# A change to a kernel

A Trainium2 kernel in raw Bass. Each change is traced through the code before it is run; then its result is given, and at the end why.

## The inputs

From the reference program:

~~~python
kernel_name = 'mk_prb_d1_jaxref_r8_fd708a'
_drawn_inputs = setup_inputs
def setup_inputs(seed: int=0):
    np.random.seed(seed)
    _w = jnp.asarray
    def _L0_attn_setup():
        import jax, jax.numpy as jnp
        import numpy as np
        N_HEADS = 16
        LOCAL_WINDOW = 64
        ROPE_BASE = 10000.0
        def _rotate_half(x):
            x1 = x[..., 0::2]
            x2 = x[..., 1::2]
            return jnp.stack((-x2, x1), axis=-1).reshape(x.shape)
        def _rope_cache(T, hd, dtype):
            half = hd // 2
            inv_freq = 1.0 / ROPE_BASE ** (jnp.arange(half, dtype=dtype) / half)
            t = jnp.arange(T, dtype=dtype)
            freqs = t[:, None] * inv_freq[None, :]
            cos = jnp.repeat(jnp.cos(freqs), 2, axis=-1)
            sin = jnp.repeat(jnp.sin(freqs), 2, axis=-1)
            return (cos, sin)
        key = jax.random.key(seed)
        k1, k2, k3, k4 = jax.random.split(key, 4)
        B, T, C = (2, 256, 128)
        x = jax.random.normal(k1, (B, T, C), dtype=jnp.float32)
        Wqkv = jax.random.normal(k2, (3 * C, C), dtype=jnp.float32) * 0.02
        Wproj = jax.random.normal(k3, (C, C), dtype=jnp.float32) * 0.02
        bproj = jax.random.normal(k4, (C,), dtype=jnp.float32) * 0.02
        return {'x': x, 'Wqkv': Wqkv, 'Wproj': Wproj, 'bproj': bproj}
    _L0_attn_in = _L0_attn_setup()
    def _L0_ffn_setup():
        import jax, jax.numpy as jnp
        import numpy as np
        NUM_EXPERTS = 8
        TOP_K = 2
        D = 128
        H = 4 * D
        B, S = (4, 256)
        key = jax.random.key(seed)
        ks = jax.random.split(key, 8)
        s = 0.02
        return {'x': jax.random.normal(ks[0], (B, S, D), dtype=jnp.float32), 'gate_w': jax.random.normal(ks[1], (NUM_EXPERTS, D), dtype=jnp.float32) * s, 'gate_b': jnp.zeros((NUM_EXPERTS,), dtype=jnp.float32), 'w1': jax.random.normal(ks[2], (NUM_EXPERTS, D, H), dtype=jnp.float32) * s, 'b1': jnp.zeros((NUM_EXPERTS, H), dtype=jnp.float32), 'w2': jax.random.normal(ks[3], (NUM_EXPERTS, H, D), dtype=jnp.float32) * s, 'b2': jnp.zeros((NUM_EXPERTS, D), dtype=jnp.float32)}
    _L0_ffn_in = _L0_ffn_setup()
    _d = {'L0_attn_x': _L0_attn_in['x'], 'L0_attn_Wqkv': _L0_attn_in['Wqkv'], 'L0_attn_Wproj': _L0_attn_in['Wproj'], 'L0_attn_bproj': _L0_attn_in['bproj'], 'L0_ffn_gate_w': _L0_ffn_in['gate_w'], 'L0_ffn_gate_b': _L0_ffn_in['gate_b'], 'L0_ffn_w1': _L0_ffn_in['w1'], 'L0_ffn_b1': _L0_ffn_in['b1'], 'L0_ffn_w2': _L0_ffn_in['w2'], 'L0_ffn_b2': _L0_ffn_in['b2']}
    _x0 = _d['L0_attn_x']
    _d['L0_attn_x'] = jax.random.normal(jax.random.fold_in(jax.random.key(seed), 1), (32, 256, 128), dtype=_x0.dtype)
    del _x0
    return _d
def setup_inputs(seed=0):
    import zlib
    import numpy as np
    out = dict(_drawn_inputs(seed))
    spreads = {'L0_ffn_gate_b': (0.0, 0.1), 'L0_ffn_b1': (0.0, 0.48), 'L0_ffn_b2': (0.0, 0.1)}
    factors = {'L0_attn_Wqkv': 6.39, 'L0_attn_Wproj': 6.27, 'L0_attn_bproj': 2.773}
    for name, (base, spread) in spreads.items():
        noise = np.random.default_rng([zlib.crc32(name.encode()), seed]).standard_normal(out[name].shape)
        drawn = base * np.exp(spread * noise) if base else spread * noise
        out[name] = jnp.asarray(drawn.astype(out[name].dtype))
    for name, factor in factors.items():
        out[name] = (out[name] * factor).astype(out[name].dtype)
    return out
~~~

## The kernel

This version passes the check below. Parts that the changes do not touch are left out, as marked.

~~~python
import concourse.bass as bass
from concourse import mybir
from contextlib import ExitStack
ENGINES = ("tensor", "vector", "scalar", "gpsimd", "sync")
class Queues:
    def __init__(self, sems):
        self.sems = sems
        self.count = {name: 0 for name in sems}
        self.lists = {e: [] for e in ENGINES}
        self.waited = {e: {} for e in ENGINES}
    def wait(self, eng, *marks):
        for mark in marks:
            if mark is None:
                continue
            name, value = mark
            if self.waited[eng].get(name, 0) < value:
                self.waited[eng][name] = value
                self.lists[eng].append(("wait", name, value))
    def put(self, eng, fn, *marks, inc=True):
        self.wait(eng, *marks)
        if not inc:
            self.lists[eng].append(("run", fn, None, 0))
            return None
        self.count[eng] += 1
        self.lists[eng].append(("run", fn, eng, 1))
        return (eng, self.count[eng])
    def dma(self, eng, sem, fn, *marks):
        self.wait(eng, *marks)
        self.count[sem] += 16
        self.lists[eng].append(("run", fn, sem, 16))
        return (sem, self.count[sem])
    def emit(self, name, eng):
        for what, *rest in self.lists[name]:
            if what == "wait":
                eng.wait_ge(self.sems[rest[0]], rest[1])
            else:
                fn, sem, n = rest
# ... lines 38 to 40 left out
def attention_moe_kernel(nc, x, wqkv, wproj, bproj, gate_w, gate_b, w1, b1, w2, b2, cf, cb, out):
# ... lines 42 to 44 left out
    ALU = mybir.AluOpType
    ACT = mybir.ActivationFunctionType
    AX = mybir.AxisListType
    P = 128
    NT = 64
    NB = 32
    NE = 8
    SL = 256
    NS = 64 + 7
    F = 512
    NEG = -3.0e38
    EPS = 1e-5
    SCALE = 8.0 ** -0.5
    NV = 6
    GRP = 8
    Dst = [nc.dram_tensor(f"stack_{i}", (2, 6, P, 256), bf16).ap() for i in range(3)]
    Xs = nc.dram_tensor("slots_x", (NS * SL, P), f32).ap()
    Ys = nc.dram_tensor("slots_y", (NS * SL, P), f32).ap()
    ctx = ExitStack()
    with ctx:
        def sb(name, shape, dt=f32):
            return ctx.enter_context(nc.sbuf_tensor(name, shape, dt))
        xr = sb("xr", [P, NT, P])
        xn = sb("xn", [P, NT, P])
        xnT = sb("xnT", [P, NT * P])
        wq_s = sb("wq_s", [P, 384])
        wp_s = sb("wp_s", [P, P])
        gw_s = sb("gw_s", [P, NE])
        bp_s = sb("bp_s", [P, P])
        gb_s = sb("gb_s", [P, NE])
        cf_s = sb("cf_s", [P, 128 + 1024 + 8 + NS])
        cb_s = sb("cb_s", [P, 7 * 128], bf16)
        identf = cf_s[:, 0:128]
# ... lines 78 to 81 left out
        identb = cb_s[:, 0:128]
# ... lines 83 to 86 left out
        bst = sb("bst", [P, 2, 6])
        mv = sb("mv", [P, NT, 2])
        nw = sb("nw", [P, 3, GRP])
        rs = sb("rs", [P, NT])
        ra = sb("ra", [P, 2, 256])
        rb = sb("rb", [P, 2, 256])
        rc = sb("rc", [P, 2, 256])
        sp = sb("sp", [P, 2, 2, 3, 256], bf16)
        r1 = sb("r1", [P, 2, 512])
        Qs = sb("Qs", [P, 3, 8 * 256], bf16)
        Ks = sb("Ks", [P, 3, 8 * 256], bf16)
        V = sb("V", [P, NV, 3, 16, 9])
        mx = sb("mx", [P, 2, 16])
        mr = sb("mr", [P, 2, 16])
        ms = sb("ms", [P, 2, 48], bf16)
        mT = sb("mT", [48, 2, P], bf16)
        PT = sb("PT", [P, 2, 1024])
# ... lines 104 to 107 left out
        w1b = sb("w1b", [P, 2, F])
        w2b = sb("w2b", [P, 2, F])
        b1b = sb("b1b", [P, 2, 4])
        b2b = sb("b2b", [P, 2, P])
        xs = sb("xs", [P, 3, 2, P])
        xsT = sb("xsT", [P, 2, SL])
        hb = sb("hb", [P, 2, 4, SL])
        yb = sb("yb", [P, 2, 2, P])
        G = sb("G", [P, NT * NE])
        t1, t2 = w1b[:, 0, :], w1b[:, 1, :]
        tot, inc_ = w2b[:, 0, :], w2b[:, 1, :]
        zer = hb[:, 0, :, :].rearrange("p a b -> p (a b)")
        oh1 = hb[:, 1, 0:2, :].rearrange("p a b -> p (a b)")
        oh2 = hb[:, 1, 2:4, :].rearrange("p a b -> p (a b)")
        Mb = sb("Mb", [P, NT * NE], bf16)
        m1 = sb("m1", [P, NT])
# ... lines 124 to 128 left out
        pos = sb("pos", [P, 2, NT], i32)
        c8 = sb("c8", [P, 6, NE])
        ones8 = sb("ones8", [P, NT])
        te = sb("te", [P, 2, NS])
# ... lines 133 to 136 left out
        ps = ctx.enter_context(nc.psum_tensor("ps", [P, 8, 512], f32))
        names = list(ENGINES[:4]) + ["d_c", "d_xr"] + [f"d_x{g}" for g in range(NT // GRP)] \
            + ["d_z", "d_sc0", "d_sc1"] \
            + [f"d_w{i}" for i in range(3)] + [f"d_r{i}" for i in range(3)] + [f"d_m{i}" for i in range(2)] \
            + [f"d_e{i}" for i in range(3)] + [f"d_ew{i}" for i in range(2)] + [f"d_ey{i}" for i in range(2)] \
            + [f"d_g{i}" for i in range(2)] + [f"d_o{i}" for i in range(2)]
        sems = {n: ctx.enter_context(nc.semaphore("s_" + n)) for n in names}
        Q = Queues(sems)
        block = ctx.enter_context(nc.Block())
        bank = {b: [] for b in range(8)}
        def mm(o, l, r, start=True, stop=True, marks=(), inc=False):
            return Q.put("tensor", lambda e: e.matmul(o, l, r, start=start, stop=stop, skip_group_check=True),
                         *marks, inc=inc)
        def tr(o, i, ident, marks=(), inc=False):
            return Q.put("tensor", lambda e: e.transpose(o, i, ident), *marks, inc=inc)
        def act(o, i, f, marks=(), **kw):
            return Q.put("scalar", lambda e: e.activation(o, i, f, **kw), *marks)
        def tt(eng, o, a, b, op, *marks):
            return Q.put(eng, lambda e: e.tensor_tensor(o, a, b, op), *marks)
        def ts(eng, o, a, s1, s2, op0, op1, *marks):
            return Q.put(eng, lambda e: e.tensor_scalar(o, a, s1, s2, op0, op1), *marks)
        def ts1(eng, o, a, s1, op0, *marks):
            return Q.put(eng, lambda e: e.tensor_scalar(o, a, s1, None, op0), *marks)
        def stt(eng, o, a, s, b, op0, op1, *marks):
            return Q.put(eng, lambda e: e.scalar_tensor_tensor(out=o, in0=a, scalar=s, in1=b, op0=op0, op1=op1),
                         *marks)
        def cp(eng, o, i, *marks):
            return Q.put(eng, lambda e: e.tensor_copy(o, i), *marks)
        d_c = None
# ... lines 166 to 173 left out
        d_b = Q.put("scalar", lambda e: e.activation(cb_s[:], cb_f, ACT.Copy), d_c)
        k0 = Q.put("vector", lambda e: e.memset(zer[:], 0.0))
        vset = Q.put("gpsimd", lambda e: e.memset(V[:].rearrange("p a b h d -> p (a b h) d")[:, :, 8:9], 1.0))
        bank[4] = [Q.put("vector", lambda e: e.memset(ps[:, 4, :], 0.0))]
# ... lines 178 to 180 left out
        d_z = None
        NZ = NS * SL // 1024
# ... lines 183 to 186 left out
        if rem:
            d_z = Q.dma("sync", "d_z", lambda e: e.dma_start(
                Xs[NZ * 1024:NS * SL, :].rearrange("(p j) c -> p (j c)", p=P), zer[:, 0:rem]), k0)
        xn_done, xr_done, xT_done = {}, {}, {}
        gate_done = None
        stat = {}
        for g in range(NT // GRP):
            us = range(g * GRP, (g + 1) * GRP)
            agg = None
            for u in us:
                a = Q.put("vector", lambda e, u=u: e.bn_stats(bst[:, u % 2, :], xr[:, u, :]),
                          d_x[g], stat.get(u - 2))
                agg = stat[u] = Q.put("vector", lambda e, u=u: e.bn_aggr(mv[:, u, :], bst[:, u % 2, :]), a)
            u0 = g * GRP
            var = mv[:, u0:u0 + GRP, 1]
            y, a_, b_ = nw[:, 0, :], nw[:, 1, :], rs[:, u0:u0 + GRP]
            k = ts1("vector", a_, var, EPS, ALU.add, agg)
            k = ts1("vector", y.bitcast(i32), a_.bitcast(i32), 1, ALU.logical_shift_right, k)
            k = ts("vector", b_.bitcast(i32), y.bitcast(i32), -1.0, float(0x5f3759df), ALU.mult, ALU.add, k)
            for it in range(4):
                k = tt("vector", y, b_, b_, ALU.mult, k)
                k = tt("vector", y, y, a_, ALU.mult, k)
                k = ts("vector", y, y, -0.5, 1.5, ALU.mult, ALU.add, k)
                k = tt("vector", b_, b_, y, ALU.mult, k)
            for u in us:
                eng = "vector" if u % 2 else "gpsimd"
                xn_done[u] = ts(eng, xn[:, u, :], xr[:, u, :], mv[:, u, 0:1], rs[:, u:u + 1],
                                ALU.subtract, ALU.mult, k)
            for u in us:
                xr_done[u] = tt("gpsimd", xr[:, u, :], xr[:, u, :], bp_s[:], ALU.add, xn_done[u], d_c)
            for q in range(GRP // 4):
                b = (g * (GRP // 4) + q) % 4
                for j in range(4):
                    u = u0 + 4 * q + j
                    k = tr(ps[:, b, j * P:(j + 1) * P], xn[:, u, :], identf, [xn_done[u], d_c, *bank[b]], inc=(j == 3))
                uu = u0 + 4 * q
                e = act(xnT[:, uu * P:(uu + 4) * P], ps[:, b, :], ACT.Copy, [k])
                bank[b] = [e]
                for j in range(4):
                    u = uu + j
                    xT_done[u] = e
                    gate_done = mm(ps[:, 4, u * NE:(u + 1) * NE], xnT[:, u * P:(u + 1) * P], gw_s[:],
                                   marks=[e, *bank[4]], inc=True)
        def b64(ap):
            return ap.unsqueeze(1).broadcast_to((P, NT, NE))
        def b8(ap):
            return ap.unsqueeze(2).broadcast_to((P, NT, NE))
        def v3(t):
            return t[:].rearrange("p (t e) -> p t e", e=NE)
        def route():
            nonlocal_bank = []
            k = Q.put("vector", lambda e: e.tensor_tensor(v3(G), ps[:, 4, :].rearrange("p (t e) -> p t e", e=NE),
                                                          b64(gb_s[:]), ALU.add), gate_done, d_c)
            bank[4] = [k]
            io = ts1("vector", c8[:, 5, :], iota8, -8.0, ALU.add)
            def pick(src, mtop, oh, k):
                k = Q.put("vector", lambda e: e.reduce_max(mtop[:], v3(src), AX.X), k)
                mk = k
                k = tt("vector", v3(t1), v3(src), b8(mtop[:]), ALU.is_equal, k)
# ... lines 246 to 283 left out
            for ex in range(1, NE - 1):
                k = stt("vector", te[:, ex % 2, :], starts, c8[:, 4, ex:ex + 1], te[:, (ex - 1) % 2, :],
                        ALU.is_ge, ALU.add, k)
            kte = cp("vector", tei[:], te[:, (NE - 2) % 2, :], k)
            return kpos, kp, kte
        kpos, kp, kte = route()
        nsc = [0, 0]
        def scatter(u, n):
            i = (2 * u + n) % 2
            nsc[i] += 1
            return Q.dma("gpsimd", f"d_sc{i}", lambda e: e.indirect_dma_start(
                out=Xs, out_offset=bass.IndirectOffsetOnAxis(ap=pos[:, n, u:u + 1], axis=0),
                in_=xn[:, u, :], in_offset=None), kpos, d_z, xn_done[u])
        rope_done, qk_done, split_done, stw, stk, vdone = {}, {}, {}, {}, {}, {}
        mT_done, mload, exp_done, pv_done, st_done, red_done, os_done = {}, {}, {}, {}, {}, {}, {}
        msp, mx_done, att_done, s_done, trq = {}, {}, {}, {}, {}
        rbd, r1d, mrd, rcp, ysd, yTd, ph = {}, {}, {}, {}, {}, {}, {}
        def qkv(u):
            b, t = divmod(u, 2)
            c0 = u * P
            k = mm(ps[:, 5, 0:384], xnT[:, c0:c0 + P], wq_s[:], marks=[xT_done[u], d_c, *bank[5]], inc=(t == 0))
            if t == 1:
                k = mm(ps[:, 5, 384:512], xnT[:, c0 - 64:c0 + 64], wq_s[:, 256:384], inc=True)
            s = u % 2
            qk = ps[:, 5, 0:256].rearrange("p (a i r h) -> p a i r h", a=2, i=4, r=2)
            a = tt("vector", ra[:, s, :], ps[:, 5, 0:256], cosT[:, t, :], ALU.mult, k, rope_done.get(u - 2))
            bo = rb[:, s, :].rearrange("p (a r h) -> p a r h", a=8, r=2)
            so = sinT[:, t, :].rearrange("p (a r h) -> p a r h", a=8, r=2)
            qs = ps[:, 5, 0:256].rearrange("p (a r h) -> p a r h", a=8, r=2)
            b0 = tt("vector", bo[:, :, 0, :], qs[:, :, 1, :], so[:, :, 0, :], ALU.mult)
            b1_ = tt("vector", bo[:, :, 1, :], qs[:, :, 0, :], so[:, :, 1, :], ALU.mult)
            vb = b % NV
            if t == 0:
                v = act(V[:, vb, 0, :, 0:8], ps[:, 5, 256:384].rearrange("p (h d) -> p h d", d=8), ACT.Copy,
                        [k, vset, pv_done.get((2 * (b - NV) + 1, 1)), b1_])
            else:
                v = act(V[:, vb, 1:3, :, 0:8], ps[:, 5, 256:512].rearrange("p (a h d) -> p a h d", a=2, d=8),
                        ACT.Copy, [k, vset, b1_])
            vdone[u] = v
            bank[5] = [b1_, v]
            rope_done[u] = tt("gpsimd", rc[:, s, :], ra[:, s, :], rb[:, s, :], ALU.add, b1_, trq.get(u - 2))
            rbd[u] = b1_
        def qkt(b):
            for t in range(2):
# ... lines 328 to 338 left out
            bank[6] = [r]
            rv = r1[:, s, :].rearrange("p (a t) -> p a t", a=2)
            mid = cp("gpsimd", sp[:, s, :, 1, :], rv, r, stw.get(b - 2))
            lo = tt("gpsimd", sp[:, s, :, 2, :], rv, sp[:, s, :, 1, :], ALU.subtract, mid)
            split_done[b] = lo
            D = Dst[b % 3]
# ... lines 345 to 351 left out
        def load(b):
            s = b % 3
            D = Dst[b % 3]
            for a, T in ((0, Qs), (1, Ks)):
                Dv = D[a].rearrange("s (d h) t -> (s d) (h t)", h=16)
                for g in range(2):
                    stk[b] = Q.dma("sync", f"d_r{s}", lambda e, g=g, T=T, Dv=Dv: e.dma_start(
                        T[64 * g:64 * g + 48, s, :], Dv[:, g * 2048:(g + 1) * 2048]),
                        stw[b], kset, st_done.get((2 * (b - 3) + 1, 1)))
        def scores(u, g):
# ... lines 362 to 368 left out
            for c in range(2):
                for h4 in range(4):
                    hh = 4 * c + h4
                    for blk in range(2):
                        j = 2 * t + blk
                        w0 = max(0, 64 * (j - 1))
                        k = mm(ps[64 * blk:64 * blk + 64, c, h4 * P:(h4 + 1) * P],
                               Qs[p0:p0 + 48, s, hh * 256 + 64 * j:hh * 256 + 64 * j + 64],
                               Ks[p0:p0 + 48, s, hh * 256 + w0:hh * 256 + w0 + P], False, True,
# ... lines 378 to 382 left out
            if g == 1:
                s2 = u % 2
                mv3 = ms[:, s2, :]
                h_ = cp("gpsimd", mv3[:, 0:16], mx[:, s2, :], m, mT_done.get(u - 2))
                r = tt("gpsimd", mr[:, s2, :], mx[:, s2, :], mv3[:, 0:16], ALU.subtract, h_, msp.get(u - 2))
                mrd[u] = r
                m_ = cp("gpsimd", mv3[:, 16:32], mr[:, s2, :], r)
                msp[u] = tt("gpsimd", mv3[:, 32:48], mr[:, s2, :], mv3[:, 16:32], ALU.subtract, m_)
        def shift(u):
            b, t = divmod(u, 2)
            s2 = u % 2
            pb = ps[0:48, 7, 0:64].bitcast(bf16)
            k = tr(pb, ms[:, s2, :], identb, [msp[u], *bank[7], d_b], inc=True)
            mT_done[u] = k
            c = act(mT[:, s2, :], pb, ACT.Copy, [k, mload.get(u - 2)])
            bank[7] = [c]
            for g in range(2):
                for part in range(3):
                    mload[u] = Q.dma("sync", f"d_m{s2}", lambda e, g=g, part=part: e.dma_start(
                        Qs[64 * g + 48 + part:64 * g + 49 + part, b % 3, :].rearrange(
                            "p (h t) -> p h t", h=8)[:, :, t * P:(t + 1) * P],
                        mT[16 * part + 8 * g:16 * part + 8 * g + 8, s2, :]),
                        c, st_done.get((2 * (b - 3) + 1, 1)))
        def scoresT(u, g):
            b, t = divmod(u, 2)
            s = b % 3
            p0 = 64 * g
            for c in range(2):
                o = ps[:, 2 + c, :].rearrange("p (h q) -> p h q", h=4)
                mm(o, identb, maskT[t].unsqueeze(1).broadcast_to((P, 4, P)), True, False,
                   [*bank[2 + c], mload[u], stk[b]])
            for c in range(2):
                for h4 in range(4):
                    hh = 4 * c + h4
                    wins = [(0, 0, P)] if t == 0 else [(64, 128, 64), (128, 192, 64)]
                    for w, q0, n in wins:
                        k = mm(ps[:, 2 + c, h4 * P + q0 - t * P:h4 * P + q0 - t * P + n],
                               Ks[p0:p0 + 51, s, hh * 256 + w:hh * 256 + w + P],
                               Qs[p0:p0 + 51, s, hh * 256 + q0:hh * 256 + q0 + n], False, True,
                               inc=(hh == 7 and (w, q0, n) == wins[-1]))
            st_done[(u, g)] = k
            i = (2 * u + g) % 2
            e = act(PT[:, i, :], ps[:, 2:4, :].rearrange("p c k -> p (c k)"), ACT.Exp,
                    [k, pv_done.get((u - 1, g))], scale=SCALE)
            bank[2] = bank[3] = [e]
            exp_done[(u, g)] = e
        def pv(u, g):
            b, t = divmod(u, 2)
            i = (2 * u + g) % 2
            vb = b % NV
            for hh in range(8):
                h = 8 * g + hh
                s_, j_ = divmod(h, 4)
                wins = [(0, 0, P)] if t == 0 else [(2, 0, 64), (1, 64, 64)]
                for w, q0, n in wins:
                    k = mm(ps[32 * j_:32 * j_ + 9, 4, s_ * P + q0:s_ * P + q0 + n],
                           V[:, vb, w, h, :], PT[:, i, hh * P + q0:hh * P + q0 + n],
                           marks=[exp_done[(u, g)], vdone[2 * b + t], *(bank[4] if g == 0 else [])],
                           inc=(hh == 7 and (w, q0, n) == wins[-1]))
            pv_done[(u, g)] = k
            if g == 1:
                os_done[u] = act(Os[:, u % 2, :], ps[:, 4, :], ACT.Copy, [k, rcp.get(u - 2)])
                bank[4] = [os_done[u]]
        def out_a(u):
            s = u % 2
            for j in range(4):
                k = tr(ps[:, 6, j * P:(j + 1) * P], Os[:, s, j * P:(j + 1) * P], identf, [os_done[u], *bank[6]],
                       inc=(j == 3))
            rcp[u] = k
            ov = ps[:, 6, :].rearrange("p (h d) -> p h d", d=32)
            r = Q.put("vector", lambda e: e.reciprocal(rd[:, s, :], ov[:, :, 8]), k, ysd.get(u - 2))
            ysd[u] = y = tt("vector", ys[:, s, :].rearrange("p (h d) -> p h d", d=8), ov[:, :, 0:8],
                            rd[:, s, :].unsqueeze(2).broadcast_to((P, 16, 8)), ALU.mult, r, yTd.get(u - 2))
            bank[6] = [y]
        def out_b(u):
            s = u % 2
            k = tr(ps[:, 7, 0:P], ys[:, s, :], identf, [ysd[u], *bank[7]], inc=True)
            yTd[u] = k
            c = act(yT[:, s, :], ps[:, 7, 0:P], ACT.Copy, [k, ph.get(u - 2)])
            bank[7] = [c]
        def out_c(u):
            s = u % 2
            c = bank[7]
            k = mm(ps[:, 7, 128:256], yT[:, s, :], wp_s[:], marks=[*c], inc=True)
            ph[u] = k
            att_done[u] = tt("vector", xr[:, u, :], ps[:, 7, 128:256], xr[:, u, :], ALU.add, k, xr_done[u])
            bank[7] = [att_done[u]]
        xsT_done, xs_ld, w_ld, gel, y_done, h_done, s1_done, s2_done, xt_pe = {}, {}, {}, {}, {}, {}, {}, {}, {}
        y_st = {}
        bankH = {"last": None}
        def eload(i, first):
            def loads(e):
                return e.dma_start(xs[:, i % 3, :, :], Xs[i * SL:(i + 1) * SL, :].rearrange("(s p) c -> p s c", p=P))
            xs_ld[i] = Q.dma("sync", f"d_e{i % 3}", loads, *first, xt_pe.get(i - 3))
        def wload(i):
            s = i % 2
            vals = {}
            def la(e):
                vals["e"] = e.value_load(tei[0:1, i:i + 1], min_val=0, max_val=NE - 1)
                return e.dma_start(w1b[:, s, :], w1[bass.ds(vals["e"], 1), :, :].rearrange("a p f -> p (a f)"))
            def lb(e):
                return e.dma_start(w2b[:, s, :], w2[bass.ds(vals["e"], 1), :, :].rearrange("a (p c) d -> p (a c d)", c=4))
            def lc(e):
                return e.dma_start(b1b[:, s, :], b1[bass.ds(vals["e"], 1), :].rearrange("a (p c) -> p (a c)", c=4))
            def ld(e):
                return e.dma_start(b2b[:, s, :], b2[bass.ds(vals["e"], 1), :].broadcast_to((P, P)))
            Q.dma("sync", f"d_ew{s}", la, kte, s1_done.get(i - 2))
            Q.dma("sync", f"d_ew{s}", lb, s2_done.get(i - 2))
            Q.dma("sync", f"d_ew{s}", lc, gel.get((i - 2, 3)))
            w_ld[i] = Q.dma("sync", f"d_ew{s}", ld, y_done.get(i - 2))
        def etr(i):
            s = i % 2
            bk = 6 + s
            for j in range(2):
                k = tr(ps[:, bk, j * P:(j + 1) * P], xs[:, i % 3, j, :], identf, [xs_ld[i], *bank[bk]], inc=(j == 1))
            xt_pe[i] = k
            xsT_done[i] = cp("vector", xsT[:, s, :], ps[:, bk, 0:SL], k, s1_done.get(i - 2))
            bank[bk] = [xsT_done[i]]
        def up(i):
            s = i % 2
            wv = w1b[:, s, :].rearrange("p (f c) -> p f c", c=4)
            for c in range(4):
                bk = 2 * s + c // 2
                o = ps[:, bk, (c % 2) * SL:(c % 2 + 1) * SL]
                k = mm(o, wv[:, :, c], xsT[:, s, :], marks=[w_ld[i], xsT_done[i], *(bank[bk] if c % 2 == 0 else [])],
                       inc=True)
                if c % 2 == 1:
                    for cc in (c - 1, c):
                        oo = ps[:, bk, (cc % 2) * SL:(cc % 2 + 1) * SL]
                        gel[(i, cc)] = act(hb[:, s, cc, :], oo, ACT.Gelu, [k, s2_done.get(i - 2)],
                                           bias=b1b[:, s, cc:cc + 1])
                    bank[bk] = [gel[(i, c)]]
            s1_done[i] = k
        def down(i):
            s = i % 2
            bk = 4 + s
            for j in range(2):
                for c in range(4):
                    k = mm(ps[:, bk, j * P:(j + 1) * P], hb[:, s, c, j * P:(j + 1) * P], w2b[:, s, c * P:(c + 1) * P],
                           c == 0, c == 3, marks=[gel[(i, 3)], *(bank[bk] if j == 0 and c == 0 else [])],
                           inc=(j == 1 and c == 3))
            s2_done[i] = k
            y_done[i] = tt("vector", yb[:, s, :, :], ps[:, bk, 0:SL].rearrange("p (j d) -> p j d", j=2),
                           b2b[:, s, :].unsqueeze(1).broadcast_to((P, 2, P)), ALU.add, k, y_st.get(i - 2))
            bank[bk] = [y_done[i]]
            y_st[i] = Q.dma("sync", f"d_ey{s}", lambda e: e.dma_start(
                Ys[i * SL:(i + 1) * SL, :].rearrange("(s p) c -> p s c", p=P), yb[:, s, :, :]), y_done[i])
        def experts(first):
            for i in range(min(2, NS)):
                eload(i, first)
                wload(i)
            etr(0)
            up(0)
            for i in range(NS):
                if i + 2 < NS:
                    eload(i + 2, first)
                if i + 1 < NS:
                    etr(i + 1)
                    up(i + 1)
                down(i)
                if i + 2 < NS:
                    wload(i + 2)
        comb, o_st, gat, o1d = {}, {}, {}, {}
        def combine(u):
            s = u % 2
            for n in range(2):
                gat[u] = Q.dma("gpsimd", f"d_g{s}", lambda e, n=n: e.indirect_dma_start(
                    out=g1[:, s, n, :], out_offset=None, in_=Ys,
                    in_offset=bass.IndirectOffsetOnAxis(ap=pos[:, n, u:u + 1], axis=0)),
                    y_st[NS - 1], y_st[NS - 2], comb.get(u - 2))
            k = stt("vector", o1[:, s, :], g1[:, s, 0, :], pw[:, 0, u:u + 1], xr[:, u, :], ALU.mult, ALU.add,
                    gat[u], att_done[u], kp, comb.get(u - 2))
            comb[u] = stt("vector", o2[:, s, :], g1[:, s, 1, :], pw[:, 1, u:u + 1], o1[:, s, :], ALU.mult, ALU.add,
                          k, o_st.get(u - 2))
            o_st[u] = Q.dma("sync", f"d_o{s}", lambda e: e.dma_start(out[u * P:(u + 1) * P, :], o2[:, s, :]), comb[u])
        def attention(b0, b1e, extra):
            u0, u1 = 2 * b0, 2 * b1e
            for n in range(u0 - 8, u1 + 2):
                def on(v):
                    return u0 <= v < u1
                if on(n + 2):
                    scores(n + 2, 0)
                if on(n):
                    scoresT(n, 0)
                if on(n - 1):
                    pv(n - 1, 1)
                if n % 2 == 0 and on(n + 6):
                    qkt((n + 6) // 2)
                if on(n + 8):
                    qkv(n + 8)
                if on(n + 2):
                    scores(n + 2, 1)
                if on(n - 1):
                    out_a(n - 1)
                if on(n):
                    scoresT(n, 1)
                    pv(n, 0)
                if on(n - 1):
                    out_b(n - 1)
                if on(n - 1):
                    out_c(n - 1)
                if on(n + 2):
                    shift(n + 2)
                if n % 2 == 0 and on(n + 4):
                    load((n + 4) // 2)
                extra(n)
        todo = [(u, n) for u in range(NT) for n in range(2)]
        last_sc = {}
        def do_scatter(n):
            for _ in range(4):
                if todo:
                    u, k = todo.pop(0)
                    last_sc[k] = scatter(u, k)
        SPLIT = 12
        attention(0, SPLIT, do_scatter)
        while todo:
            do_scatter(0)
        experts([last_sc[0], last_sc[1]])
        ready = list(range(NT))
        def do_combine(n):
            for _ in range(2):
                if ready and ready[0] in att_done and ready[0] < n - 1:
                    combine(ready.pop(0))
        attention(SPLIT, NB, do_combine)
        while ready:
            combine(ready.pop(0))
        Q.wait("sync", o_st[NT - 1], o_st[NT - 2])
        @block.sync
        def _(e):
            Q.emit("sync", e)
        @block.tensor
        def _(e):
            Q.emit("tensor", e)
        @block.vector
        def _(e):
            Q.emit("vector", e)
# ... lines 619 to 624 left out
def _constants():
# ... lines 626 to 632 left out
    C = np.repeat(cos[:, d // 2], 16, axis=1)
    S = np.repeat(sin[:, d // 2] * sign, 16, axis=1)
    C = np.concatenate([C, C], 1).reshape(2, 128, 256).transpose(1, 0, 2).reshape(128, 512)
    S = np.concatenate([S, S], 1).reshape(2, 128, 256).transpose(1, 0, 2).reshape(128, 512)
# ... lines 637 to 640 left out
    def allowed(q, k):
        return (k <= q) & (q - k <= 64)
    r = np.arange(128)
    mS, mT = [], []
# ... lines 645 to 653 left out
def kernel(**inputs):
# ... lines 655 to 669 left out
    args = [nc.dram_tensor(k, a.shape, _mybir.dt.from_np(a.dtype), kind="ExternalInput").ap()
            for k, a in arrays.items()]
    o = nc.dram_tensor("out_0", (8192, 128), _mybir.dt.float32, kind="ExternalOutput").ap()
# ... lines 673 to 676 left out
~~~

## The check

Each version is built for the chip and then run in the instruction-level simulator with its race detector on. The run must end, and the outputs must be finite and agree with the reference within bounds. A version can fail by a data race, a semaphore race, a deadlock, NaN or inf, wrong values, a read of memory that it has not written, or a refusal by the build. The simulator fills memory that was never written with NaN and refuses most reads of bytes that still belong to an earlier tile.

## Change 1, to the kernel above

~~~diff
--- before.py
+++ after.py
@@ -55,9 +55,12 @@
     NEG = -3.0e38
     EPS = 1e-5
     SCALE = 8.0 ** -0.5
+    CUT = 28
+    NW = 4
     NV = 6
     GRP = 8
     Dst = [nc.dram_tensor(f"stack_{i}", (2, 6, P, 256), bf16).ap() for i in range(3)]
+    Md = nc.dram_tensor("maxima", (2, 48, P), bf16).ap()
     Xs = nc.dram_tensor("slots_x", (NS * SL, P), f32).ap()
     Ys = nc.dram_tensor("slots_y", (NS * SL, P), f32).ap()
     ctx = ExitStack()
@@ -105,17 +108,17 @@
         rd = sb("rd", [P, 2, 16])
         ys = sb("ys", [P, 2, P])
         yT = sb("yT", [P, 2, P])
-        w1b = sb("w1b", [P, 2, F])
-        w2b = sb("w2b", [P, 2, F])
-        b1b = sb("b1b", [P, 2, 4])
-        b2b = sb("b2b", [P, 2, P])
-        xs = sb("xs", [P, 3, 2, P])
-        xsT = sb("xsT", [P, 2, SL])
+        wv_ = xn[:, 0:8 * NW, :].rearrange("p (n a b) c -> p n a (b c)", n=NW, a=2)
+        w1b, w2b = wv_[:, :, 0, :], wv_[:, :, 1, :]
+        b1b = sb("b1b", [P, NW, 4])
+        b2b = xn[:, 32:32 + NW, :]
+        tmp = sb("tmp", [P, 4, F])
+        xs = xn[:, 36:44, :].rearrange("p (n a) c -> p n a c", a=2)
+        xsT = xn[:, 44:50, :].rearrange("p (n a) c -> p n (a c)", a=2)
         hb = sb("hb", [P, 2, 4, SL])
-        yb = sb("yb", [P, 2, 2, P])
+        yb = xn[:, 50:54, :].rearrange("p (n a) c -> p n a c", a=2)
         G = sb("G", [P, NT * NE])
-        t1, t2 = w1b[:, 0, :], w1b[:, 1, :]
-        tot, inc_ = w2b[:, 0, :], w2b[:, 1, :]
+        t1, t2, tot, inc_ = (tmp[:, i, :] for i in range(4))
         zer = hb[:, 0, :, :].rearrange("p a b -> p (a b)")
         oh1 = hb[:, 1, 0:2, :].rearrange("p a b -> p (a b)")
         oh2 = hb[:, 1, 2:4, :].rearrange("p a b -> p (a b)")
@@ -138,7 +141,7 @@
         names = list(ENGINES[:4]) + ["d_c", "d_xr"] + [f"d_x{g}" for g in range(NT // GRP)] \
             + ["d_z", "d_sc0", "d_sc1"] \
             + [f"d_w{i}" for i in range(3)] + [f"d_r{i}" for i in range(3)] + [f"d_m{i}" for i in range(2)] \
-            + [f"d_e{i}" for i in range(3)] + [f"d_ew{i}" for i in range(2)] + [f"d_ey{i}" for i in range(2)] \
+            + [f"d_e{i}" for i in range(4)] + [f"d_ew{i}" for i in range(NW)] + [f"d_v{i}" for i in range(2)] + [f"d_ey{i}" for i in range(2)] \
             + [f"d_g{i}" for i in range(2)] + [f"d_o{i}" for i in range(2)]
         sems = {n: ctx.enter_context(nc.semaphore("s_" + n)) for n in names}
         Q = Queues(sems)
@@ -187,46 +190,45 @@
         if rem:
             d_z = Q.dma("sync", "d_z", lambda e: e.dma_start(
                 Xs[NZ * 1024:NS * SL, :].rearrange("(p j) c -> p (j c)", p=P), zer[:, 0:rem]), k0)
-        xn_done, xr_done, xT_done = {}, {}, {}
-        gate_done = None
-        stat = {}
-        for g in range(NT // GRP):
+        xn_done, xT_done, stat = {}, {}, {}
+        g_done = {}
+        def norm(g):
             us = range(g * GRP, (g + 1) * GRP)
-            agg = None
             for u in us:
                 a = Q.put("vector", lambda e, u=u: e.bn_stats(bst[:, u % 2, :], xr[:, u, :]),
                           d_x[g], stat.get(u - 2))
-                agg = stat[u] = Q.put("vector", lambda e, u=u: e.bn_aggr(mv[:, u, :], bst[:, u % 2, :]), a)
+                stat[u] = Q.put("vector", lambda e, u=u: e.bn_aggr(mv[:, u, :], bst[:, u % 2, :]), a)
             u0 = g * GRP
             var = mv[:, u0:u0 + GRP, 1]
             y, a_, b_ = nw[:, 0, :], nw[:, 1, :], rs[:, u0:u0 + GRP]
-            k = ts1("vector", a_, var, EPS, ALU.add, agg)
+            k = ts1("vector", a_, var, EPS, ALU.add, stat[u0 + GRP - 1])
             k = ts1("vector", y.bitcast(i32), a_.bitcast(i32), 1, ALU.logical_shift_right, k)
             k = ts("vector", b_.bitcast(i32), y.bitcast(i32), -1.0, float(0x5f3759df), ALU.mult, ALU.add, k)
-            for it in range(4):
+            for _ in range(3):
                 k = tt("vector", y, b_, b_, ALU.mult, k)
                 k = tt("vector", y, y, a_, ALU.mult, k)
                 k = ts("vector", y, y, -0.5, 1.5, ALU.mult, ALU.add, k)
                 k = tt("vector", b_, b_, y, ALU.mult, k)
             for u in us:
-                eng = "vector" if u % 2 else "gpsimd"
-                xn_done[u] = ts(eng, xn[:, u, :], xr[:, u, :], mv[:, u, 0:1], rs[:, u:u + 1],
+                xn_done[u] = ts("vector", xn[:, u, :], xr[:, u, :], mv[:, u, 0:1], rs[:, u:u + 1],
                                 ALU.subtract, ALU.mult, k)
-            for u in us:
-                xr_done[u] = tt("gpsimd", xr[:, u, :], xr[:, u, :], bp_s[:], ALU.add, xn_done[u], d_c)
+        def gates(g):
             for q in range(GRP // 4):
-                b = (g * (GRP // 4) + q) % 4
+                u0 = g * GRP + 4 * q
                 for j in range(4):
-                    u = u0 + 4 * q + j
-                    k = tr(ps[:, b, j * P:(j + 1) * P], xn[:, u, :], identf, [xn_done[u], d_c, *bank[b]], inc=(j == 3))
-                uu = u0 + 4 * q
-                e = act(xnT[:, uu * P:(uu + 4) * P], ps[:, b, :], ACT.Copy, [k])
-                bank[b] = [e]
+                    k = tr(ps[:, 7, j * P:(j + 1) * P], xn[:, u0 + j, :], identf,
+                           [xn_done[u0 + j], d_c, *bank[7]], inc=(j == 3))
+                e = act(xnT[:, u0 * P:(u0 + 4) * P], ps[:, 7, :], ACT.Copy, [k])
+                bank[7] = [e]
                 for j in range(4):
-                    u = uu + j
+                    u = u0 + j
                     xT_done[u] = e
-                    gate_done = mm(ps[:, 4, u * NE:(u + 1) * NE], xnT[:, u * P:(u + 1) * P], gw_s[:],
-                                   marks=[e, *bank[4]], inc=True)
+                    k = mm(ps[:, 5, (u % GRP) * NE:(u % GRP + 1) * NE], xnT[:, u * P:(u + 1) * P], gw_s[:],
+                           marks=[e, *bank[5]], inc=True)
+            gv = G[:, g * GRP * NE:(g + 1) * GRP * NE].rearrange("p (t e) -> p t e", e=NE)
+            g_done[g] = tt("vector", gv, ps[:, 5, 0:GRP * NE].rearrange("p (t e) -> p t e", e=NE),
+                           gb_s[:].unsqueeze(1).broadcast_to((P, GRP, NE)), ALU.add, k, d_c)
+            bank[5] = [g_done[g]]
         def b64(ap):
             return ap.unsqueeze(1).broadcast_to((P, NT, NE))
         def b8(ap):
@@ -234,10 +236,7 @@
         def v3(t):
             return t[:].rearrange("p (t e) -> p t e", e=NE)
         def route():
-            nonlocal_bank = []
-            k = Q.put("vector", lambda e: e.tensor_tensor(v3(G), ps[:, 4, :].rearrange("p (t e) -> p t e", e=NE),
-                                                          b64(gb_s[:]), ALU.add), gate_done, d_c)
-            bank[4] = [k]
+            k = g_done[NT // GRP - 1]
             io = ts1("vector", c8[:, 5, :], iota8, -8.0, ALU.add)
             def pick(src, mtop, oh, k):
                 k = Q.put("vector", lambda e: e.reduce_max(mtop[:], v3(src), AX.X), k)
@@ -286,15 +285,16 @@
                         ALU.is_ge, ALU.add, k)
             kte = cp("vector", tei[:], te[:, (NE - 2) % 2, :], k)
             return kpos, kp, kte
-        kpos, kp, kte = route()
+        routed = {}
         nsc = [0, 0]
         def scatter(u, n):
             i = (2 * u + n) % 2
             nsc[i] += 1
             return Q.dma("gpsimd", f"d_sc{i}", lambda e: e.indirect_dma_start(
                 out=Xs, out_offset=bass.IndirectOffsetOnAxis(ap=pos[:, n, u:u + 1], axis=0),
-                in_=xn[:, u, :], in_offset=None), kpos, d_z, xn_done[u])
+                in_=xn[:, u, :], in_offset=None), routed['pos'], d_z, xn_done[u])
         rope_done, qk_done, split_done, stw, stk, vdone = {}, {}, {}, {}, {}, {}
+        mst = {}
         mT_done, mload, exp_done, pv_done, st_done, red_done, os_done = {}, {}, {}, {}, {}, {}, {}
         msp, mx_done, att_done, s_done, trq = {}, {}, {}, {}, {}
         rbd, r1d, mrd, rcp, ysd, yTd, ph = {}, {}, {}, {}, {}, {}, {}
@@ -321,7 +321,7 @@
                         ACT.Copy, [k, vset, b1_])
             vdone[u] = v
             bank[5] = [b1_, v]
-            rope_done[u] = tt("gpsimd", rc[:, s, :], ra[:, s, :], rb[:, s, :], ALU.add, b1_, trq.get(u - 2))
+            rope_done[u] = tt("vector", rc[:, s, :], ra[:, s, :], rb[:, s, :], ALU.add, b1_, trq.get(u - 2))
             rbd[u] = b1_
         def qkt(b):
             for t in range(2):
@@ -338,7 +338,7 @@
                    split_done.get(b - 2))
             bank[6] = [r]
             rv = r1[:, s, :].rearrange("p (a t) -> p a t", a=2)
-            mid = cp("gpsimd", sp[:, s, :, 1, :], rv, r, stw.get(b - 2))
+            mid = act(sp[:, s, :, 1, :], rv, ACT.Copy, [r, stw.get(b - 2)])
             lo = tt("gpsimd", sp[:, s, :, 2, :], rv, sp[:, s, :, 1, :], ALU.subtract, mid)
             split_done[b] = lo
             D = Dst[b % 3]
@@ -369,6 +369,10 @@
             for c in range(2):
                 for h4 in range(4):
                     hh = 4 * c + h4
+                    if t == 0:
+                        k = mm(ps[:, c, h4 * P:(h4 + 1) * P], Qs[p0:p0 + 48, s, hh * 256:hh * 256 + P],
+                               Ks[p0:p0 + 48, s, hh * 256:hh * 256 + P], False, True, inc=(hh == 7))
+                        continue
                     for blk in range(2):
                         j = 2 * t + blk
                         w0 = max(0, 64 * (j - 1))
@@ -381,28 +385,30 @@
                 ALU.max, negate=True), k, mrd.get(u - 2))
             bank[0] = bank[1] = [m]
             if g == 1:
-                s2 = u % 2
-                mv3 = ms[:, s2, :]
-                h_ = cp("gpsimd", mv3[:, 0:16], mx[:, s2, :], m, mT_done.get(u - 2))
-                r = tt("gpsimd", mr[:, s2, :], mx[:, s2, :], mv3[:, 0:16], ALU.subtract, h_, msp.get(u - 2))
-                mrd[u] = r
-                m_ = cp("gpsimd", mv3[:, 16:32], mr[:, s2, :], r)
-                msp[u] = tt("gpsimd", mv3[:, 32:48], mr[:, s2, :], mv3[:, 16:32], ALU.subtract, m_)
+                red_done[u] = m
+        def msplit(u):
+            m = red_done[u]
+            s2 = u % 2
+            mv3 = ms[:, s2, :]
+            h_ = cp("vector", mv3[:, 0:16], mx[:, s2, :], m, mT_done.get(u - 2))
+            r = tt("vector", mr[:, s2, :], mx[:, s2, :], mv3[:, 0:16], ALU.subtract, h_, msp.get(u - 2))
+            mrd[u] = r
+            m_ = cp("vector", mv3[:, 16:32], mr[:, s2, :], r)
+            msp[u] = tt("vector", mv3[:, 32:48], mr[:, s2, :], mv3[:, 16:32], ALU.subtract, m_)
         def shift(u):
             b, t = divmod(u, 2)
             s2 = u % 2
-            pb = ps[0:48, 7, 0:64].bitcast(bf16)
-            k = tr(pb, ms[:, s2, :], identb, [msp[u], *bank[7], d_b], inc=True)
+            pb = ps[0:48, 5, 0:64].bitcast(bf16)
+            k = tr(pb, ms[:, s2, :], identb, [msp[u], *bank[5], d_b], inc=True)
             mT_done[u] = k
-            c = act(mT[:, s2, :], pb, ACT.Copy, [k, mload.get(u - 2)])
-            bank[7] = [c]
+            c = act(mT[:, s2, :], pb, ACT.Copy, [k, mst.get(u - 2)])
+            bank[5] = [c]
+            mst[u] = Q.dma("sync", f"d_v{s2}", lambda e: e.dma_start(Md[s2], mT[:, s2, :]), c, mload.get(u - 2))
             for g in range(2):
-                for part in range(3):
-                    mload[u] = Q.dma("sync", f"d_m{s2}", lambda e, g=g, part=part: e.dma_start(
-                        Qs[64 * g + 48 + part:64 * g + 49 + part, b % 3, :].rearrange(
-                            "p (h t) -> p h t", h=8)[:, :, t * P:(t + 1) * P],
-                        mT[16 * part + 8 * g:16 * part + 8 * g + 8, s2, :]),
-                        c, st_done.get((2 * (b - 3) + 1, 1)))
+                mload[u] = Q.dma("sync", f"d_m{s2}", lambda e, g=g: e.dma_start(
+                    Qs[64 * g + 48:64 * g + 51, b % 3, :].rearrange("p (h t) -> p h t", h=8)[:, :, t * P:(t + 1) * P],
+                    Md[s2].rearrange("(a h) t -> a h t", a=3)[:, 8 * g:8 * g + 8, :]),
+                    mst[u], st_done.get((2 * (b - 3) + 1, 1)))
         def scoresT(u, g):
             b, t = divmod(u, 2)
             s = b % 3
@@ -465,17 +471,17 @@
             c = bank[7]
             k = mm(ps[:, 7, 128:256], yT[:, s, :], wp_s[:], marks=[*c], inc=True)
             ph[u] = k
-            att_done[u] = tt("vector", xr[:, u, :], ps[:, 7, 128:256], xr[:, u, :], ALU.add, k, xr_done[u])
+            att_done[u] = tt("vector", xr[:, u, :], ps[:, 7, 128:256], xr[:, u, :], ALU.add, k)
             bank[7] = [att_done[u]]
         xsT_done, xs_ld, w_ld, gel, y_done, h_done, s1_done, s2_done, xt_pe = {}, {}, {}, {}, {}, {}, {}, {}, {}
-        y_st = {}
+        y_st, b_ld = {}, {}
         bankH = {"last": None}
         def eload(i, first):
             def loads(e):
-                return e.dma_start(xs[:, i % 3, :, :], Xs[i * SL:(i + 1) * SL, :].rearrange("(s p) c -> p s c", p=P))
-            xs_ld[i] = Q.dma("sync", f"d_e{i % 3}", loads, *first, xt_pe.get(i - 3))
-        def wload(i):
-            s = i % 2
+                return e.dma_start(xs[:, i % 4, :, :], Xs[i * SL:(i + 1) * SL, :].rearrange("(s p) c -> p s c", p=P))
+            xs_ld[i] = Q.dma("sync", f"d_e{i % 4}", loads, *first, xt_pe.get(i - 4))
+        def wload(i, first):
+            s = i % NW
             vals = {}
             def la(e):
                 vals["e"] = e.value_load(tei[0:1, i:i + 1], min_val=0, max_val=NE - 1)
@@ -486,62 +492,66 @@
                 return e.dma_start(b1b[:, s, :], b1[bass.ds(vals["e"], 1), :].rearrange("a (p c) -> p (a c)", c=4))
             def ld(e):
                 return e.dma_start(b2b[:, s, :], b2[bass.ds(vals["e"], 1), :].broadcast_to((P, P)))
-            Q.dma("sync", f"d_ew{s}", la, kte, s1_done.get(i - 2))
-            Q.dma("sync", f"d_ew{s}", lb, s2_done.get(i - 2))
-            Q.dma("sync", f"d_ew{s}", lc, gel.get((i - 2, 3)))
-            w_ld[i] = Q.dma("sync", f"d_ew{s}", ld, y_done.get(i - 2))
+            Q.dma("sync", f"d_ew{s}", la, routed['te'], *first, s1_done.get(i - NW))
+            Q.dma("sync", f"d_ew{s}", lb, s2_done.get(i - NW))
+            Q.dma("sync", f"d_ew{s}", lc, gel.get((i - NW, 3)))
+            w_ld[i] = Q.dma("sync", f"d_ew{s}", ld, y_done.get(i - NW))
+            b_ld[i] = tt("gpsimd", b2b[:, s, :], b2b[:, s, :], bp_s[:], ALU.add, w_ld[i], d_c)
         def etr(i):
             s = i % 2
-            bk = 6 + s
+            bk = 7
             for j in range(2):
-                k = tr(ps[:, bk, j * P:(j + 1) * P], xs[:, i % 3, j, :], identf, [xs_ld[i], *bank[bk]], inc=(j == 1))
+                k = tr(ps[:, bk, j * P:(j + 1) * P], xs[:, i % 4, j, :], identf, [xs_ld[i], *bank[bk]], inc=(j == 1))
             xt_pe[i] = k
-            xsT_done[i] = cp("vector", xsT[:, s, :], ps[:, bk, 0:SL], k, s1_done.get(i - 2))
+            xsT_done[i] = cp("vector", xsT[:, i % 3, :], ps[:, bk, 0:SL], k, s1_done.get(i - 3))
             bank[bk] = [xsT_done[i]]
         def up(i):
             s = i % 2
-            wv = w1b[:, s, :].rearrange("p (f c) -> p f c", c=4)
+            sw = i % NW
+            wv = w1b[:, sw, :].rearrange("p (f c) -> p f c", c=4)
             for c in range(4):
                 bk = 2 * s + c // 2
                 o = ps[:, bk, (c % 2) * SL:(c % 2 + 1) * SL]
-                k = mm(o, wv[:, :, c], xsT[:, s, :], marks=[w_ld[i], xsT_done[i], *(bank[bk] if c % 2 == 0 else [])],
+                k = mm(o, wv[:, :, c], xsT[:, i % 3, :], marks=[w_ld[i], xsT_done[i], *(bank[bk] if c % 2 == 0 else [])],
                        inc=True)
                 if c % 2 == 1:
                     for cc in (c - 1, c):
                         oo = ps[:, bk, (cc % 2) * SL:(cc % 2 + 1) * SL]
                         gel[(i, cc)] = act(hb[:, s, cc, :], oo, ACT.Gelu, [k, s2_done.get(i - 2)],
-                                           bias=b1b[:, s, cc:cc + 1])
+                                           bias=b1b[:, sw, cc:cc + 1])
                     bank[bk] = [gel[(i, c)]]
             s1_done[i] = k
         def down(i):
             s = i % 2
-            bk = 4 + s
+            bk = 5 + s
+            sw = i % NW
             for j in range(2):
                 for c in range(4):
-                    k = mm(ps[:, bk, j * P:(j + 1) * P], hb[:, s, c, j * P:(j + 1) * P], w2b[:, s, c * P:(c + 1) * P],
+                    k = mm(ps[:, bk, j * P:(j + 1) * P], hb[:, s, c, j * P:(j + 1) * P], w2b[:, sw, c * P:(c + 1) * P],
                            c == 0, c == 3, marks=[gel[(i, 3)], *(bank[bk] if j == 0 and c == 0 else [])],
                            inc=(j == 1 and c == 3))
             s2_done[i] = k
             y_done[i] = tt("vector", yb[:, s, :, :], ps[:, bk, 0:SL].rearrange("p (j d) -> p j d", j=2),
-                           b2b[:, s, :].unsqueeze(1).broadcast_to((P, 2, P)), ALU.add, k, y_st.get(i - 2))
+                           b2b[:, sw, :].unsqueeze(1).broadcast_to((P, 2, P)), ALU.add, k, b_ld[i], y_st.get(i - 2))
             bank[bk] = [y_done[i]]
             y_st[i] = Q.dma("sync", f"d_ey{s}", lambda e: e.dma_start(
                 Ys[i * SL:(i + 1) * SL, :].rearrange("(s p) c -> p s c", p=P), yb[:, s, :, :]), y_done[i])
         def experts(first):
-            for i in range(min(2, NS)):
+            for i in range(3):
                 eload(i, first)
-                wload(i)
+                wload(i, first)
             etr(0)
+            etr(1)
             up(0)
             for i in range(NS):
+                if i + 3 < NS:
+                    eload(i + 3, first)
+                    wload(i + 3, first)
                 if i + 2 < NS:
-                    eload(i + 2, first)
+                    etr(i + 2)
                 if i + 1 < NS:
-                    etr(i + 1)
                     up(i + 1)
                 down(i)
-                if i + 2 < NS:
-                    wload(i + 2)
         comb, o_st, gat, o1d = {}, {}, {}, {}
         def combine(u):
             s = u % 2
@@ -551,59 +561,65 @@
                     in_offset=bass.IndirectOffsetOnAxis(ap=pos[:, n, u:u + 1], axis=0)),
                     y_st[NS - 1], y_st[NS - 2], comb.get(u - 2))
             k = stt("vector", o1[:, s, :], g1[:, s, 0, :], pw[:, 0, u:u + 1], xr[:, u, :], ALU.mult, ALU.add,
-                    gat[u], att_done[u], kp, comb.get(u - 2))
+                    gat[u], att_done[u], routed['weights'], comb.get(u - 2))
             comb[u] = stt("vector", o2[:, s, :], g1[:, s, 1, :], pw[:, 1, u:u + 1], o1[:, s, :], ALU.mult, ALU.add,
                           k, o_st.get(u - 2))
             o_st[u] = Q.dma("sync", f"d_o{s}", lambda e: e.dma_start(out[u * P:(u + 1) * P, :], o2[:, s, :]), comb[u])
-        def attention(b0, b1e, extra):
-            u0, u1 = 2 * b0, 2 * b1e
-            for n in range(u0 - 8, u1 + 2):
-                def on(v):
-                    return u0 <= v < u1
-                if on(n + 2):
-                    scores(n + 2, 0)
-                if on(n):
-                    scoresT(n, 0)
-                if on(n - 1):
-                    pv(n - 1, 1)
-                if n % 2 == 0 and on(n + 6):
-                    qkt((n + 6) // 2)
-                if on(n + 8):
-                    qkv(n + 8)
-                if on(n + 2):
-                    scores(n + 2, 1)
-                if on(n - 1):
-                    out_a(n - 1)
-                if on(n):
-                    scoresT(n, 1)
-                    pv(n, 0)
-                if on(n - 1):
-                    out_b(n - 1)
-                if on(n - 1):
-                    out_c(n - 1)
-                if on(n + 2):
-                    shift(n + 2)
-                if n % 2 == 0 and on(n + 4):
-                    load((n + 4) // 2)
-                extra(n)
+        def on(v):
+            return 0 <= v < NT
         todo = [(u, n) for u in range(NT) for n in range(2)]
+        ready = list(range(NT))
         last_sc = {}
-        def do_scatter(n):
-            for _ in range(4):
-                if todo:
-                    u, k = todo.pop(0)
-                    last_sc[k] = scatter(u, k)
-        SPLIT = 12
-        attention(0, SPLIT, do_scatter)
-        while todo:
-            do_scatter(0)
-        experts([last_sc[0], last_sc[1]])
-        ready = list(range(NT))
-        def do_combine(n):
-            for _ in range(2):
-                if ready and ready[0] in att_done and ready[0] < n - 1:
-                    combine(ready.pop(0))
-        attention(SPLIT, NB, do_combine)
+        norm(0)
+        norm(1)
+        gates(0)
+        for n in range(-8, NT + 2):
+            if on(n):
+                scoresT(n, 0)
+            if on(n - 1):
+                pv(n - 1, 1)
+            if on(n + 2):
+                scores(n + 2, 0)
+            if n % 2 == 0 and on(n + 6):
+                qkt((n + 6) // 2)
+            if on(n + 8):
+                qkv(n + 8)
+            if n % 2 == 0 and on(n + 4):
+                load((n + 4) // 2)
+            if on(n + 2):
+                scores(n + 2, 1)
+            if on(n - 1):
+                out_a(n - 1)
+            if on(n + 2):
+                msplit(n + 2)
+            if on(n):
+                scoresT(n, 1)
+            if on(n - 1):
+                out_b(n - 1)
+            if on(n):
+                pv(n, 0)
+            if on(n - 1):
+                out_c(n - 1)
+            if on(n + 2):
+                shift(n + 2)
+            if n + 10 < NT // GRP:
+                norm(n + 10)
+            if 1 <= n + 9 < NT // GRP:
+                gates(n + 9)
+            if n == 0:
+                routed["pos"], routed["weights"], routed["te"] = route()
+            if n > 0:
+                for _ in range(5):
+                    if todo:
+                        u, k = todo.pop(0)
+                        last_sc[k] = scatter(u, k)
+            if n == CUT:
+                assert not todo
+                experts([last_sc[0], last_sc[1]])
+            if n > CUT:
+                for _ in range(2):
+                    if ready and ready[0] < n - 1:
+                        combine(ready.pop(0))
         while ready:
             combine(ready.pop(0))
         Q.wait("sync", o_st[NT - 1], o_st[NT - 2])
~~~

### Trace

1. The diff, hunk by hunk.
   - Constants `CUT`, `NW` and DRAM `Md` (2,48,128).
   - `w1b, w2b, b2b, xs, xsT, yb` become views of `xn`; `tmp` is new; `b1b` grows to 4 slots.
   - Semaphores: `d_e` 4, `d_ew` 4, `d_v` 2.
   - The norm loop becomes `norm` and `gates` (banks 7 and 5), with three Newton steps and no bias add into `xr`.
   - `route` starts from `g_done[7]`; its results go into `routed`.
   - The rope add moves to vector and `mid` to scalar.
   - `scores` gets one matmul for t == 0; `msplit` is separate, on vector.
   - `shift` uses bank 5 and goes through `Md`.
   - `att_done` drops `xr_done`; `b_ld` adds `bp_s` to `b2b`.
   - Experts move to banks 7, 0-3 and 5/6, with 4 weight slots, 4 xs slots and 3 xsT slots.
   - One loop, n = -8..65, with experts at n = 28.

2. Views of `xn`. Weights take 0:32 (n=4, a=2, so b=4; 4*128=512 contiguous), b2b 32:36, xs 36:44, xsT 44:50, yb 50:54. They are disjoint and inside 64. `tmp` adds 8 KiB per partition, while the removed buffers exceed 16 KiB, so space shrinks.

3. Who still reads `xn` when the views are first written? The readers are the `gates` transposes and the scatters. `eload` and `la` wait `*first`, the last marks on d_sc0 and d_sc1. Here i = (2u+n)%2 = n, so each mark is that semaphore's full total and all 128 scatters have landed. Scatters waited `routed['pos']`, which follows `g_done[7]`, which waits the last gate matmul, after every transpose. `lb`, `lc` and `ld` sit behind `la`'s waits on sync. xsT is written after `xs_ld`, and yb after that. Closed.

4. Scatter count: five per n from n = 1, so 5*26 = 130 >= 128 by n = 26, and the assertion at 28 holds. `route()` runs at n = 0, before the first scatter.

5. Norm and gates. norm(0), norm(1) and gates(0) come first; n=-8 gives norm(2), gates(1); n=-3 gives norm(7); n=-2 gives gates(7). qkv(0) at n=-8 needs tile 0, present; qkv(8) at n=0 needs gates(1), present. `nw` is reused on vector, but each group's `a_` write waits that group's last stat, a later vector count than the old readers. The seed error of about 3% falls to about 2e-3, 5e-6, then below fp32 rounding, so three steps suffice.

6. In the printed lines, bank 5 is shared by gates, qkv, shift and down. gates waits `*bank[5]` and leaves `[g_done[g]]`; qkv waits it and leaves `[b1_, v]`; shift waits it and leaves `[c]`; down(0) waits that. Gate matmuls are single matmuls at disjoint columns, each with start. The Trainium skill says start clears bits and not data, so earlier gate columns survive until the vector read.

7. Bank 4 is live across experts: at n=28 `pv(28,0)` has written it and `pv(28,1)` comes at n=29. Experts use 0-3 in `up`, 7 in `etr` and `5 + s` (5, 6) in `down`; none is 4. Rows 9..31 of each quadrant keep the zero memset, which pv waits through `bank[4]`. Banks 0/1 were reduced by scores(30,1), 2/3 were read by the exp of (28,1), 6 by `y`, 7 by att_done[27]; all marks are in the lists. Closed.

8. Expert slots. At i=0: eload(3), wload(3), slot 3 fresh; etr(2) uses xsT slot 2, fresh. At i=1: wload(4), slot 0, waits s1, s2, gel and y_done of 0, all emitted; etr(3), slot 0, waits s1_done[0]. At i=30: wload(33), slot 1, waits y_done[29]; etr(32) waits s1_done[29]. At i=70 no loads remain, down(70). xs: eload(i+3) waits xt_pe[i-1], emitted. d_ew: the wait for 64 per slot is met before the next load, since s1_done(i-NW) follows w_ld. Gelu(i+1) waits s2_done[i-1]. Deadlock? Sync's wload(i+3) waits y_done[i-1], which needs y_st[i-3] and b_ld[i-1], both issued earlier. No cycle.

9. `b_ld`: gpsimd updates b2b in place after `w_ld[i]`; y_done waits b_ld[i]; the next `ld` waits y_done. Ordered. Value: bproj now enters times the sum of the two `pw` weights, so it is right if they sum to 1. Those lines of route are left out; a top-2 normalised gate would give 1.

10. `Md`: row 16a + h; the read takes a = 0..2, h = 8g..8g+7 into Qs rows 64g+48+a, the same mapping as the old `mT[16*part+8*g...]`. The store waits `c` and mload[u-2]; the loads wait `mst[u]`; the mT copy waits mst[u-2]. The Trainium skill says a dependent DMA must wait the first DMA's semaphore, and it does. Both loads are in d_m's value, and scoresT waits it. Qs reuse waits st_done(2b-5,1), emitted at n=2b-5, before load at 2b-4. The Qs side has partitions in dim 0 only.

11. `scores` t == 0: old blocks j=0 and 1 both had w0 = 0, so one 128-row matmul gives the same values; the increment comes at hh == 7. The leading mask lines are left out and unchanged.

12. `msplit`: h_ waits m and mT_done(u-2); r waits h_ and msp(u-2); m_ waits r. The next `mx` write waits mrd[u-2], after both reads of mx. `mid` on scalar waits r and stw(b-2); `lo` waits mid, and split_done covers both readers of r1.

13. Loop order. exp(n,0) waits pv_done(n-1,0), emitted last iteration; exp(n,1) waits pv_done(n-1,1), emitted above it. `att_done` writes `xr` on vector after a PE chain that follows norm. Combine takes u < n-1, so att_done[u] exists; it waits both last y_st marks.

14. `route` now runs in mid-attention at n=0. Any PSUM bank that its left-out part uses was idle before; whether it waits `bank[...]` cannot be seen. At that point pv(0,0) is live in bank 4, whose printed use in route is removed.

15. Weighing: no printed line shows a fault. The riskiest new access is expert data written over `xn`, closed by `*first` with both full scatter totals. What remains is route's unseen bank waits (a race) and the weight sum (wrong values). The forecast is a pass.

Verdict before the run: it passes the check (chance of passing: 80 in 100).

### Result

The version passed the check.

## Why change 1 passed

A near version failed with a data race:

~~~text
PsumBankConflict: PSUM bank conflict (core 0): DVE READ(ps) and the earlier PE WRITE(ps) both use PSUM bank 4, partitions 0-31, and nothing orders them: the earlier instruction is PE instruction #3813 and engine DVE is only synchronized with PE instructions through #3794.
Prior Instruction I-7543 :  PE Matmult out=[dt.float32@ps_set+2304:[[4096, 9], [1, 128]]] in=[dt.float32@PT_set+1024:[[2048, 128], [1, 128]], dt.float32@V_set+936:[[2592, 128], [1, 9]]] start_tensor_calc=True stop_tensor_calc=True tile_size=(128, 32) tile_position=(0, 0) 
[cut]
~~~

From that version to this one:

~~~diff
--- before.py
+++ after.py
@@ -500,5 +500,5 @@
         def etr(i):
             s = i % 2
-            bk = 6 + s
+            bk = 7
             for j in range(2):
                 k = tr(ps[:, bk, j * P:(j + 1) * P], xs[:, i % 4, j, :], identf, [xs_ld[i], *bank[bk]], inc=(j == 1))
@@ -524,5 +524,5 @@
         def down(i):
             s = i % 2
-            bk = 4 + s
+            bk = 5 + s
             sw = i % NW
             for j in range(2):
~~~

The easiest break is PSUM bank 4 across `if n == CUT:`. At n = 28, `pv(28,0)` has filled its columns 0 to 255. `experts` then runs, and `pv(28,1)` follows at n = 29. By the code, `pv` waits only through `*(bank[4] if g == 0 else [])`, so the g = 1 half waits for no reader of bank 4. This holds only if no other work touches bank 4 between the halves. `bk = 5 + s` ensures it: `down` uses banks 5 and 6, whose next writers wait on `bank[5]` and `bank[6]`; `up` uses 0 to 3 and `etr` uses 7.

The near version had `bk = 4 + s`. The message's write decodes to `pv(28,1)`, first head: ps offset 2304 is bank 4, column 256; PT offset 1024 is g = 1; V offset 936 is vb = 2, h = 8. The DVE read is likely `y_done[70]`. The 18 matmuls of `scoresT(29,0)` separate `down(70)` from that write, which matches #3794 and #3813. The Trainium skill's PSUM page gives the rule: two engines on one bank and quadrant must be ordered. By the code, `down` would also overwrite the columns of `pv(28,0)`; the run stopped before any such result was seen.

The trace in hindsight. The forecast was right. Step 7 decided it: bank 4 is live across experts and "none is 4". It did not say that `pv(28,1)` skips the wait on `bank[4]`, which is why a vector read of that bank by the experts goes unordered; a PE write there would also overwrite the columns of `pv(28,0)`.

Step 2, "the removed buffers exceed 16 KiB", is false: `w1b`, `w2b`, `b2b`, `xs`, `xsT` and `yb` held 4 + 4 + 1 + 3 + 2 + 2 = exactly 16 KiB per partition. The space still shrinks.

Step 9's weight sum and step 14's PSUM waits rested on left-out lines of `route`. The pass settles both as far as the check goes: values agree within its bounds and no race was reported. Neither is settled for a chip.

To carry over. When a block of work is inserted between two halves of a PSUM accumulation buffer's life, list the bank's writers on both sides and find any that skips the bank's wait list; the inserted work must stay off that bank, unless that writer is ordered after it and it spoils nothing that the first half left there.
